# A change to a kernel

A Trainium2 kernel in raw Bass. Each change is traced through the code before it is run; then its result is given, and at the end why.

## The inputs

From the reference program:

~~~python
kernel_name = 'mk_adj_preln_d2_adj_r2_608ef7'
_drawn_inputs = setup_inputs
def setup_inputs(seed: int=0):
    np.random.seed(seed)
    _w = jnp.asarray
    def _rec_inputs():
        import jax
        import jax.numpy as jnp
        _gk = jax.random.key(seed)
        x = -0.0002928 + 1 * jax.random.normal(jax.random.fold_in(_gk, 1), (4096, 256), jnp.float32)
        _a = jax.random.bernoulli(jax.random.fold_in(_gk, 2), 0.000976562, (4096, 4096))
        _a = jnp.logical_or(_a, jnp.swapaxes(_a, -1, -2))
        _a = jnp.logical_or(_a, jnp.eye(4096, dtype=bool))
        _af = _a.astype(jnp.float32)
        adj = _af
        return (x, adj)
    x, adj = _rec_inputs()
    def _L0_gnn_setup():
        import jax, jax.numpy as jnp
        import numpy as np
        N = 4096
        D = 256
        L = 2
        NEG_SLOPE = 0.01
        def _gat_layer(x, W, adj):
            proj = x @ W
            Wh, Ws = jnp.split(proj, 2, axis=-1)
            scores = Wh @ Ws.T
            a = jax.nn.softmax(scores, axis=-1) * adj
            out = a @ Wh
            out = out + x
            return jax.nn.leaky_relu(out, NEG_SLOPE)
        key = jax.random.key(seed)
        k1, k2, k3 = jax.random.split(key, 3)
        inputs = jax.random.normal(k1, (N, D), dtype=jnp.float32)
        adj = jax.random.randint(k2, (N, N), 0, 2).astype(jnp.float32)
        W_stack = jax.random.normal(k3, (L, D, 2 * D), dtype=jnp.float32) * (1.0 / np.sqrt(D))
        return {'inputs': inputs, 'adj': adj, 'W_stack': W_stack}
    _L0_gnn_all = _L0_gnn_setup()
    _L0_gnn_in = {k: v for k, v in _L0_gnn_all.items() if k in ('W_stack',)}
    del _L0_gnn_all
    def _L1_gnn_setup():
        import jax, jax.numpy as jnp
        import numpy as np
        N = 4096
        IN_C = 256
        OUT_C = 256
        key = jax.random.key(seed)
        k1, k2, k3 = jax.random.split(key, 3)
        adj_matrix = jax.random.uniform(k1, (N, N), dtype=jnp.float32)
        x = jax.random.uniform(k2, (N, IN_C), dtype=jnp.float32)
        weight = jax.random.uniform(k3, (IN_C, OUT_C), dtype=jnp.float32) / 4 - 0.125
        return {'x': x, 'adj_matrix': adj_matrix, 'weight': weight}
    _L1_gnn_all = _L1_gnn_setup()
    _L1_gnn_in = {k: v for k, v in _L1_gnn_all.items() if k in ('weight',)}
    del _L1_gnn_all
    return {'x': x, 'adj': adj, 'L0_gnn_W_stack': _L0_gnn_in['W_stack'], 'L1_gnn_weight': _L1_gnn_in['weight']}
def setup_inputs(seed=0):
    import zlib
    import numpy as np
    out = dict(_drawn_inputs(seed))
    spreads = {}
    factors = {'L0_gnn_W_stack': 3.848}
    for name, (base, spread) in spreads.items():
        noise = np.random.default_rng([zlib.crc32(name.encode()), seed]).standard_normal(out[name].shape)
        drawn = base * np.exp(spread * noise) if base else spread * noise
        out[name] = jnp.asarray(drawn.astype(out[name].dtype))
    for name, factor in factors.items():
        out[name] = (out[name] * factor).astype(out[name].dtype)
    return out
~~~

## The kernel

This version passes the check below. Parts that the changes do not touch are left out, as marked.

~~~python
from contextlib import ExitStack
import concourse.bass as bass
from concourse import mybir
def gnn_kernel(nc, x, adj, w_stack, w_conv, out):
    f32 = mybir.dt.float32
    f32r = mybir.dt.float32r
    bf16 = mybir.dt.bfloat16
    ALU = mybir.AluOpType
    ACT = mybir.ActivationFunctionType
    AX = mybir.AxisListType
    ds = bass.ds
    P = 128
    N, D = x.shape
    LAYERS = w_stack.shape[0]
    TILES = N // P
    DH = D // P
    CW = 512
    CHUNKS = N // CW
    TPC = CW // P
    AW = 1024
    PIECES = N // AW
    CPP = AW // CW
    GROUPS = 4
    TPG = TILES // GROUPS
    EPS = 1e-5
    SLOPE = 0.01
    LEAD = 2
    COUNT_OWN_AT = (1, 3)
    COUNT_AT = (5, 7)
    COMPARE_AT = (0, 1, 3, 5)
# ... lines 31 to 33 left out
    with ctx:
        def sem(name):
            return ctx.enter_context(nc.semaphore(name))
        h_dram = nc.dram_tensor("h_dram", ((LAYERS + 1) * N, D), f32).ap()
        x1_dram = nc.dram_tensor("x1_dram", (N, D), f32).ap()
        adj_bf_dram = nc.dram_tensor("adj_bf_dram", (PIECES, N, AW), bf16).ap()
        wht_dram = nc.dram_tensor("wht_dram", (TILES * P, 2 * DH * P), f32).ap()
        def sb(name, shape, dt, scope=ctx):
            return scope.enter_context(nc.sbuf_tensor(name, shape, dt))
# ... lines 43 to 81 left out
        S = sb("S", [P, 2, N], f32, attn_scope)
# ... lines 83 to 85 left out
        x_in = sb("x_in", [P, 2, D], f32, attn_scope)
        x1_out = sb("x1_out", [P, 2, D], f32, attn_scope)
        adj_bf = sb("adj_bf", [P, 2, AW], bf16, attn_scope)
        chunk_max = sb("chunk_max", [P, 2, CHUNKS], f32, attn_scope)
        neg_max = sb("neg_max", [P, 2], f32, attn_scope)
        exp_sum = sb("exp_sum", [P, 2, CHUNKS], f32, attn_scope)
        row_sum = sb("row_sum", [P, 2], f32, attn_scope)
        inv_sum = sb("inv_sum", [P, 2], f32, attn_scope)
        attn_scope.close()
        layer_scope.close()
        conv_scope = ExitStack()
        x1 = sb("x1", [P, TILES, D], f32, conv_scope)
        adj_t = sb("adj_t", [P, 2, TILES, P], bf16, conv_scope)
        v_raw = sb("v_raw", [P, DH, D], f32, conv_scope)
        v_hi = sb("v_hi", [P, DH, D], f32r, conv_scope)
        v_lo = sb("v_lo", [P, DH, D], f32r, conv_scope)
        gch = sb("gch", [P, 2, TPC, D], f32, conv_scope)
        gt_hi = sb("gt_hi", [P, 2, DH, CW], f32r, conv_scope)
        gt_lo = sb("gt_lo", [P, 2, DH, CW], f32r, conv_scope)
        adj_tile = sb("adj_tile", [P, 2, N], f32, conv_scope)
        conv_y = sb("conv_y", [P, 3, D], f32, conv_scope)
        conv_out = sb("conv_out", [P, 2, D], f32, conv_scope)
        conv_scope.close()
        bank = [ctx.enter_context(nc.psum_tensor(f"bank{b}", [P, CW], f32)) for b in range(8)]
        SCORE_BANKS, TURN_BANKS, ACC_BANKS = bank[0:4], bank[4:6], bank[6:8]
        HT_BANKS, WH_BANKS, WS_BANKS, NAT_BANKS = bank[0:2], bank[2:4], bank[4:6], bank[6:8]
        G_BANKS = bank[2:4], bank[4:6]
        ident_zeroed, ident_ready = sem("ident_zeroed"), sem("ident_ready")
        x_landed = [sem(f"x_landed{g}") for g in range(GROUPS)]
        x1_landed = [sem(f"x1_landed{i}") for i in range(CHUNKS)]
        x1_ready, x1_stored = sem("x1_ready"), [sem(f"x1_stored{p}") for p in range(2)]
        stats_ready, tile_stats_ready = sem("stats_ready"), sem("tile_stats_ready")
        compared, bf_stored = sem("compared"), [sem(f"bf_stored{p}") for p in range(2)]
        inexact_row_ready, inexact_most_ready = sem("inexact_row_ready"), sem("inexact_most_ready")
        flag_ready = sem("flag_ready")
        adj_t_landed, adj_t_copied = [sem(f"adj_t_landed{p}") for p in range(2)], sem("adj_t_copied")
        radicand_ready, root_ready, ln_step = sem("radicand_ready"), sem("root_ready"), sem("ln_step")
        ln_coef_ready, h0_ready = sem("ln_coef_ready"), sem("h0_ready")
        w_landed, w_hi_ready, w_lo_ready = sem("w_landed"), sem("w_hi_ready"), sem("w_lo_ready")
        hch_landed = [sem(f"hch_landed{p}") for p in range(2)]
        ht_turned, ht_hi_ready, ht_lo_ready = sem("ht_turned"), sem("ht_hi_ready"), sem("ht_lo_ready")
        proj_made, proj_hi_ready, proj_lo_ready = sem("proj_made"), sem("proj_hi_ready"), sem("proj_lo_ready")
        nat_turned, nat_hi_copied, nat_lo_copied = sem("nat_turned"), sem("nat_hi_copied"), sem("nat_lo_copied")
        wt_stored = [sem(f"wt_stored{p}") for p in range(2)]
        wht_landed = [sem(f"wht_landed{p}") for p in range(2)]
        hres_landed = [sem(f"hres_landed{p}") for p in range(2)]
        adj_landed = [sem(f"adj_landed{q}") for q in range(PIECES)]
        scores_made, scores_copied, neg_max_ready = sem("scores_made"), sem("scores_copied"), sem("neg_max_ready")
        exp_done, masked, deg_counted = sem("exp_done"), sem("masked"), sem("deg_counted")
        turned, pt_hi_ready, pt_lo_ready = sem("turned"), sem("pt_hi_ready"), sem("pt_lo_ready")
        accumulated, acc_free = sem("accumulated"), sem("acc_free")
        row_sum_ready, inv_sum_ready, h_next_ready, tile_finished = sem("row_sum_ready"), sem("inv_sum_ready"), sem("h_next_ready"), sem("tile_finished")
        h_stored = [sem(f"h_stored{p}") for p in range(2)]
        v_landed, v_hi_ready, v_lo_ready = sem("v_landed"), sem("v_hi_ready"), sem("v_lo_ready")
        gch_ready, gt_turned = sem("gch_ready"), sem("gt_turned")
        gt_hi_ready, gt_lo_ready = sem("gt_hi_ready"), sem("gt_lo_ready")
        conv_proj_made, conv_proj_hi, conv_proj_lo = sem("conv_proj_made"), sem("conv_proj_hi"), sem("conv_proj_lo")
        adj_tile_landed = [sem(f"adj_tile_landed{p}") for p in range(2)]
        conv_step, conv_out_ready = sem("conv_step"), sem("conv_out_ready")
        out_stored = [sem(f"out_stored{p}") for p in range(2)]
        CONV = LAYERS * TILES
        H0_STORES = 16 * CHUNKS // 2
        PAIR = 2
        def first(i):
            return isinstance(i, int) and i == 0
        def rows(ap, start, tiles):
            return ap[ds(start, tiles * P), :].rearrange("(t p) d -> p t d", p=P)
        def three_passes(pe, acc, stationary, moving, start, stop):
            (s_hi, s_lo), (m_hi, m_lo) = stationary, moving
            pe.matmul(acc, s_hi, m_hi, start=start, stop=False)
            pe.matmul(acc, s_hi, m_lo, start=False, stop=False)
            return pe.matmul(acc, s_lo, m_hi, start=False, stop=stop)
        def by_adjacency(engine, exact, general):
            engine.wait_ge(flag_ready, 1)
            changed = engine.value_load(inexact_flag[0:1, 0:1], min_val=0, max_val=AW)
            with engine.If(changed == 0):
                exact()
            with engine.Else():
                general()
        block = ctx.enter_context(nc.Block())
        @block.sync
        def _(sp):
            for g in range(GROUPS):
                sp.dma_start(x_all[:, g * TPG:(g + 1) * TPG, :],
                             rows(x, g * TPG * P, TPG)).then_inc(x_landed[g], 16)
            with sp.Fori(0, LAYERS) as l:
                def load_chunk(i, par, i2=None):
                    if i2 is not None:
                        sp.wait_ge(h_stored[par], l * (16 * TILES // 2) + i2 * 16 + 16)
                    sp.dma_start(hch[:, par], rows(h_dram, l * N + i * CW, TPC)
                                 ).then_inc(hch_landed[par], 16)
                for p in range(2):
                    sp.wait_ge(h_stored[p], l * (H0_STORES - 16 + 16 * TILES // 2) + 16)
                    sp.wait_ge(x1_stored[p], l * (16 * TILES // 2) + 16)
                sp.dma_start(w_raw[:], w_rows[ds(l * D, D), :].rearrange("(k p) n -> p k n", p=P)
                             ).then_inc(w_landed, 16)
                def load_adj(t, q):
                    sp.dma_start(adj_ring[:, q, :], adj[ds(t * P, P), q * AW:(q + 1) * AW]
                                 ).then_inc(adj_landed[q], 16)
                def load_wht(t, par):
                    sp.dma_start(wht[:, par].rearrange("p a b n -> p (a b n)").bitcast(f32),
                                 wht_dram[ds(t * P, P), :]).then_inc(wht_landed[par], 16)
                def load_hres(t, par):
                    sp.dma_start(h_res[:, par, :], h_dram[ds(l * N + t * P, P), :]
                                 ).then_inc(hres_landed[par], 16)
                    sp.dma_start(x_in[:, par, :], x[ds(t * P, P), :]).then_inc(hres_landed[par], 16)
                def store_bf(t, q):
                    sp.wait_ge(deg_counted, (l * TILES + t) * CHUNKS + (q + 1) * CPP)
                    sp.dma_start(adj_bf_dram[q, ds(t * P, P), :], adj_bf[:, q % 2, :]
                                 ).then_inc(bf_stored[q % 2], 16)
                def store_wt(i, par):
                    sp.wait_ge(proj_hi_ready, (l * CHUNKS + i) * 4 + DH)
                    sp.wait_ge(proj_lo_ready, (l * CHUNKS + i) * 4 + DH)
                    for part, tile in enumerate((wt_hi, wt_lo)):
                        for half in range(DH):
                            col = (part * DH + half) * P
                            sp.dma_start(
                                wht_dram[ds(i * CW, CW), col:col + P].rearrange("(t p) n -> p t n", p=P),
                                tile[:, par, half, :].bitcast(f32).rearrange("p (t n) -> p t n", n=P)
                            ).then_inc(wt_stored[par], 16)
                for par in range(2):
                    load_chunk(par, par)
                for q in range(PIECES):
                    load_adj(0, q)
                def proj_step(i, par, i2, more):
                    store_wt(i, par)
                    if more:
                        sp.wait_ge(ht_turned, (l * CHUNKS + i) * DH + DH)
                        load_chunk(i + 2, par, i2 + 1)
                with sp.Fori(0, CHUNKS // 2 - 1) as i2:
                    for par in range(2):
                        proj_step(i2 * 2 + par, par, i2, True)
                for par in range(2):
                    proj_step(CHUNKS - PAIR + par, par, None, False)
                for p in range(2):
                    sp.wait_ge(wt_stored[p], (l + 1) * (16 * 2 * DH * CHUNKS // 2))
                for par in range(2):
                    load_wht(par, par)
                sp.wait_ge(scores_made, l * (TILES * CHUNKS) + 1)
                load_hres(0, 0)
                for q in range(2):
                    store_bf(0, q)
                def ahead(t, par, more):
                    g = l * TILES + t
                    if more:
                        sp.wait_ge(scores_made, g * CHUNKS + CHUNKS)
                        load_wht(t + 2, par)
                    for q in range(PIECES):
                        sp.wait_ge(compared, g * CHUNKS + (q + 1) * CPP)
                        load_adj(t + 1, q)
                        if q == 1:
# ... lines 237 to 241 left out
                    store_bf(t + 1, 1)
                with sp.Fori(0, TILES // 2 - 1) as t2:
                    for par in range(2):
                        ahead(t2 * 2 + par, par, True)
                ahead(TILES - PAIR, 0, False)
                for q in range(2, PIECES):
                    store_bf(TILES - 1, q)
# ... lines 249 to 251 left out
            def load_x1(i):
                sp.dma_start(x1[:, i * TPC:(i + 1) * TPC, :], rows(x1_dram, i * CW, TPC)
                             ).then_inc(x1_landed[i], 16)
            load_x1(0)
            sp.dma_start(v_raw[:], w_conv.rearrange("(k p) n -> p k n", p=P)).then_inc(v_landed, 16)
            for i in range(1, CHUNKS - 1):
                load_x1(i)
            def load_turned(t, par, q):
                sp.dma_start_transpose(adj_t[:, par, q * AW // P:(q + 1) * AW // P, :],
                                       adj_bf_dram[q, ds(t * P, P), :]).then_inc(adj_t_landed[par], 16)
# ... lines 262 to 272 left out
            def conv_exact():
                with sp.Fori(0, TILES // 2 - 1) as t2:
                    for par in range(2):
                        for q in range(PIECES):
                            sp.wait_ge(adj_t_copied, (t2 * 2 + par) * PIECES + q + 1)
                            load_turned(t2 * 2 + par + PAIR, par, q)
            def conv_general():
                for par in range(2):
                    sp.dma_start(adj_tile[:, par, :], adj[par * P:(par + 1) * P, :]
                                 ).then_inc(adj_tile_landed[par], 16)
                with sp.Fori(0, TILES // 2 - 1) as t2:
                    for par in range(2):
                        sp.wait_ge(turned, (CONV + t2 * 2 + par) * CHUNKS + CHUNKS)
                        sp.dma_start(adj_tile[:, par, :], adj[ds((t2 * 2 + par + PAIR) * P, P), :]
                                     ).then_inc(adj_tile_landed[par], 16)
            by_adjacency(sp, conv_exact, conv_general)
# ... lines 289 to 291 left out
        def _(pool):
            pool.memset(ident[:], 0.0).then_inc(ident_zeroed, 1)
            pool.wait_ge(ident_zeroed, 1)
            pool.affine_select(out=ident[:], in_=ident[:], compare_op=ALU.not_equal, fill=1.0, base=0,
                               pattern=[[-1, P]], channel_multiplier=1).then_inc(ident_ready, 1)
            with pool.Fori(0, LAYERS) as l:
                with pool.Fori(0, TILES // 2) as t2:
                    for par in range(2):
                        g = l * TILES + t2 * 2 + par
# ... lines 301 to 312 left out
        def _(act):
            for g in range(GROUPS):
# ... lines 315 to 318 left out
                for par in range(2):
                    chunk = g * 2 + par
                    with act.Fori(chunk * TPC, (chunk + 1) * TPC) as t:
                        act.activation(x_all[:, ds(t, 1), :], x_all[:, ds(t, 1), :], ACT.Relu,
                                       bias=ln_bias[:, ds(t, 1)], scale=ln_scale[:, ds(t, 1)]
# ... lines 324 to 329 left out
            def turned_hi(n, par):
                act.wait_ge(turned, n + 1)
                act.copy(pt_hi[:, par, :], TURN_BANKS[par][:, :]).then_inc(pt_hi_ready, 1)
            with act.Fori(0, LAYERS) as l:
                act.wait_ge(w_landed, (l + 1) * 16)
                act.copy(w_hi[:], w_raw[:]).then_inc(w_hi_ready, 1)
                def ht_hi_part(i, par):
                    for half in range(DH):
                        act.wait_ge(ht_turned, (l * CHUNKS + i) * DH + half + 1)
                        act.copy(ht_hi[:, par, half, :], HT_BANKS[half][:, :]).then_inc(ht_hi_ready, 1)
                def proj_hi_part(i, par, i2, m):
                    act.wait_ge(proj_made, (l * CHUNKS + i) * 4 + m + 1)
                    if m < DH:
                        if m == 0 and not first(i2):
                            act.wait_ge(wt_stored[par], (l * (CHUNKS // 2) + i2) * (16 * 2 * DH))
                        act.copy(wt_hi[:, par, m, :], WH_BANKS[m][:, :]).then_inc(proj_hi_ready, 1)
                    else:
                        act.copy(ws_hi[:, m - DH, ds(i * CW, CW)], WS_BANKS[m - DH][:, :]
                                 ).then_inc(proj_hi_ready, 1)
                def proj_step(i, par, i2, more):
                    for m in range(3):
                        proj_hi_part(i, par, i2, m)
                    if more:
                        ht_hi_part(i + 1, 1 - par)
                    for b in range(2):
                        act.wait_ge(nat_turned, (l * CHUNKS + i) * 4 + b + 1)
                        act.copy(wh_hi[:, ds(i * TPC + 2 * b, 2), :],
                                 NAT_BANKS[b][:, :].rearrange("p (t d) -> p t d", d=D)
                                 ).then_inc(nat_hi_copied, 1)
                    proj_hi_part(i, par, i2, 3)
                ht_hi_part(0, 0)
                for par in range(2):
                    proj_step(par, par, 0, True)
                with act.Fori(1, CHUNKS // 2 - 1) as i2:
                    for par in range(2):
                        proj_step(i2 * 2 + par, par, i2, True)
                for par in range(2):
                    proj_step(CHUNKS - PAIR + par, par, CHUNKS // 2 - 1, par == 0)
                def exp_chunk(t, par, c):
                    g = l * TILES + t
                    if c == 0:
                        act.wait_ge(neg_max_ready, g + 1)
                    s = S[:, par, c * CW:(c + 1) * CW]
                    act.activation(s, s, ACT.Exp, bias=neg_max[:, par:par + 1],
                                   accum_out=exp_sum[:, par, c:c + 1]).then_inc(exp_done, 1)
                def count_degree(t, q):
                    g = l * TILES + t
                    act.wait_ge(adj_landed[q], (g + 1) * 16)
                    if not (first(t) and q < 2):
                        act.wait_ge(compared, g * CHUNKS + (q - 1) * CPP)
                        act.wait_ge(bf_stored[q % 2], g * (16 * PIECES // 2) + (q // 2) * 16)
                    act.activation(adj_bf[:, q % 2, :], adj_ring[:, q, :], ACT.Copy,
                                   accum_out=deg_part[:, ds(t, 1), q:q + 1]
                                   ).then_inc(deg_counted, CPP)
                def store_h(t, par):
                    act.wait_ge(h_next_ready, l * TILES + t + 1)
                    act.dma_start(h_dram[ds((l + 1) * N + t * P, P), :], h_next[:, par, :]
                                  ).then_inc(h_stored[par], 16)
                    act.wait_ge(x1_ready, l * TILES + t + 1)
                    act.dma_start(x1_dram[ds(t * P, P), :], x1_out[:, par, :]).then_inc(x1_stored[par], 16)
                def step(t, par, more, before):
                    n = (l * TILES + t) * CHUNKS
                    for c in range(CHUNKS):
                        if c < CHUNKS - 1:
                            turned_hi(n + c + 1, (c + 1) % 2)
                        elif more:
                            turned_hi(n + CHUNKS, 0)
                        if c < 4:
                            exp_chunk(t, par, c + 4)
                        if more and c >= 6:
                            exp_chunk(t + 1, 1 - par, 2 * (c - 6))
                            exp_chunk(t + 1, 1 - par, 2 * (c - 6) + 1)
                        if more and c in COUNT_AT:
                            count_degree(t + 1, COUNT_AT.index(c))
                        if c in COUNT_OWN_AT:
                            count_degree(t, 2 + COUNT_OWN_AT.index(c))
                        if c == 2 and before:
                            store_h(t - 1, 1 - par)
                act.wait_ge(scores_made, l * (TILES * CHUNKS) + 1)
                for q in range(2):
                    count_degree(0, q)
                for c in range(4):
                    exp_chunk(0, 0, c)
                turned_hi(l * TILES * CHUNKS, 0)
                for par in range(2):
                    step(par, par, True, par == 1)
                with act.Fori(1, TILES // 2 - 1) as t2:
                    for par in range(2):
                        step(t2 * 2 + par, par, True, True)
                for par in range(2):
                    step(TILES - PAIR + par, par, par == 0, True)
                act.wait_ge(compared, (l + 1) * (TILES * CHUNKS))
                for p in range(2):
                    act.wait_ge(bf_stored[p], (l + 1) * (16 * TILES * PIECES // 2))
                act.wait_ge(x1_ready, (l + 1) * TILES)
                store_h(TILES - 1, 1)
            def normalise(i, par):
                for j in range(TPC):
                    act.activation(gch[:, par, j, :], x1[:, ds(i * TPC + j, 1), :], ACT.Relu,
                                   bias=ln_bias[:, ds(i * TPC + j, 1)],
                                   scale=ln_scale[:, ds(i * TPC + j, 1)]).then_inc(gch_ready, 1)
            act.wait_ge(radicand_ready, GROUPS + 1)
            act.activation(root[:], radicand[:], ACT.Sqrt).then_inc(root_ready, 1)
            act.wait_ge(ln_coef_ready, GROUPS + 1)
            for i in range(CHUNKS - 1):
                act.wait_ge(x1_landed[i], 16)
                if i == 0:
                    normalise(0, 0)
            act.wait_ge(v_landed, 16)
            act.copy(v_hi[:], v_raw[:]).then_inc(v_hi_ready, 1)
            def gt_hi_part(i, par):
                for half in range(DH):
                    act.wait_ge(gt_turned, i * DH + half + 1)
                    act.copy(gt_hi[:, par, half, :], HT_BANKS[half][:, :]).then_inc(gt_hi_ready, 1)
            def conv_proj_step(i, par, more):
                if more:
                    normalise(i + 1, 1 - par)
                    gt_hi_part(i + 1, 1 - par)
                for b in range(2):
                    act.wait_ge(conv_proj_made, i * 2 + b + 1)
                    act.copy(wh_hi[:, ds(i * TPC + 2 * b, 2), :],
                             G_BANKS[par][b][:, :].rearrange("p (t d) -> p t d", d=D)).then_inc(conv_proj_hi, 1)
            gt_hi_part(0, 0)
            with act.Fori(0, CHUNKS // 2 - 1) as i2:
                for par in range(2):
                    conv_proj_step(i2 * 2 + par, par, True)
            act.wait_ge(x1_landed[CHUNKS - 1], 16)
            for par in range(2):
                conv_proj_step(CHUNKS - PAIR + par, par, par == 0)
            def store_out(t, par):
                act.wait_ge(conv_out_ready, t + 1)
                act.dma_start(out[ds(t * P, P), :], conv_out[:, par, :]).then_inc(out_stored[par], 16)
            def copy_turned(t, par, t2, q):
                if q == 0:
                    act.wait_ge(adj_t_landed[par], (t2 + 1) * (16 * PIECES))
                act.wait_ge(accumulated, CONV * CHUNKS + (t * PIECES + q - 1) * CPP)
                act.copy(pt[:, q % 2].rearrange("p a (j n) -> p (a j) n", n=P),
                         adj_t[:, par, q * AW // P:(q + 1) * AW // P, :]).then_inc(adj_t_copied, 1)
            def exact_step(t, par, t2, more, before):
                for q in range(PIECES):
                    copy_turned(t, par, t2, q)
                    if q == 2 and before:
                        store_out(t - 1, 1 - par)
            def general_step(t, par, t2, more, before):
                for c in range(CHUNKS):
                    if c < CHUNKS - 1 or more:
                        turned_hi((CONV + t) * CHUNKS + c + 1, (c + 1) % 2)
                    if c == 3 and before:
                        store_out(t - 1, 1 - par)
            def over_tiles(step):
                for par in range(2):
                    step(par, par, 0, True, par == 1)
                with act.Fori(1, TILES // 2 - 1) as t2:
                    for par in range(2):
                        step(t2 * 2 + par, par, t2, True, True)
                for par in range(2):
                    step(TILES - PAIR + par, par, TILES // 2 - 1, par == 0, True)
                store_out(TILES - 1, 1)
            def conv_general():
                turned_hi(CONV * CHUNKS, 0)
                over_tiles(general_step)
            by_adjacency(act, lambda: over_tiles(exact_step), conv_general)
        @block.vector
        def _(dve):
            done = [0]
            def ln_link(ins):
                done[0] += 1
                ins.then_inc(ln_step, 1)
                dve.wait_ge(ln_step, done[0])
            def coefficients(n, tiles, conv):
                mean_e, mean_o, sq_e, sq_o = (stats[:, tiles, s] for s in (1, 4, 2, 5))
                var = variance[:, tiles]
                ln_link(dve.tensor_tensor(mean2[:, tiles], mean_e, mean_o, ALU.add))
                ln_link(dve.tensor_tensor(var, mean_e, mean_o, ALU.subtract))
                ln_link(dve.scalar_tensor_tensor(var, var, D / 4, var, ALU.mult, ALU.mult))
                ln_link(dve.tensor_tensor(var, var, sq_e, ALU.add))
                ln_link(dve.tensor_tensor(var, var, sq_o, ALU.add))
                kinds = slice(0, 2) if conv else slice(0, 1)
                if conv:
                    degree = radicand[:, 1, tiles]
                    ln_link(dve.tensor_reduce(degree, deg_part[:, tiles, :], AX.X, ALU.add))
                    ln_link(dve.tensor_scalar(degree, degree, 1.0, None, ALU.add))
                dve.tensor_scalar(radicand[:, 0, tiles], var, 1.0 / D, EPS, ALU.mult, ALU.add).then_inc(radicand_ready, 1)
                dve.wait_ge(radicand_ready, n)
                dve.wait_ge(root_ready, n)
                r, a, f = inv_root[:, kinds, tiles], radicand[:, kinds, tiles], root[:, kinds, tiles]
                ln_link(dve.reciprocal(r, f))
                ln_link(dve.scalar_tensor_tensor(f, r, -0.5, r, ALU.mult, ALU.mult))
                ln_link(dve.tensor_tensor(f, f, a, ALU.mult))
                ln_link(dve.scalar_tensor_tensor(r, f, 1.5, r, ALU.add, ALU.mult))
                if conv:
                    ln_link(dve.tensor_tensor(ln_scale[:, tiles], inv_root[:, 0, tiles], inv_root[:, 1, tiles],
                                              ALU.mult))
                else:
                    ln_link(dve.tensor_copy(ln_scale[:, tiles], inv_root[:, 0, tiles]))
                dve.scalar_tensor_tensor(ln_bias[:, tiles], mean2[:, tiles], -0.5, ln_scale[:, tiles], ALU.mult,
                                         ALU.mult).then_inc(ln_coef_ready, 1)
            for g in range(GROUPS):
                dve.wait_ge(x_landed[g], 16)
                with dve.Fori(g * TPG, (g + 1) * TPG) as t:
                    dve.bn_stats(stats[:, ds(t, 1), :], x_all[:, ds(t, 1), :]).then_inc(stats_ready, 1)
                dve.wait_ge(stats_ready, (g + 1) * TPG)
                coefficients(g + 1, slice(g * TPG, (g + 1) * TPG), False)
            dve.memset(inexact[:, 0:PIECES], 0.0).then_inc(acc_free, 2)
# ... lines 534 to 536 left out
            def turned_lo(n, par):
                dve.wait_ge(turned, n + 1)
                dve.wait_ge(pt_hi_ready, n + 1)
                dve.tensor_tensor(pt_lo[:, par, :], TURN_BANKS[par][:, :], pt_hi[:, par, :].bitcast(f32),
                                  ALU.subtract).then_inc(pt_lo_ready, 1)
            with dve.Fori(0, LAYERS) as l:
                dve.wait_ge(w_landed, (l + 1) * 16)
                dve.wait_ge(w_hi_ready, l + 1)
                dve.tensor_tensor(w_lo[:], w_raw[:], w_hi[:].bitcast(f32), ALU.subtract).then_inc(w_lo_ready, 1)
                def ht_lo_part(i, par):
                    for half in range(DH):
                        dve.wait_ge(ht_hi_ready, (l * CHUNKS + i) * DH + half + 1)
                        dve.tensor_tensor(ht_lo[:, par, half, :], HT_BANKS[half][:, :],
                                          ht_hi[:, par, half, :].bitcast(f32), ALU.subtract
                                          ).then_inc(ht_lo_ready, 1)
                def proj_lo_part(i, par, m):
                    dve.wait_ge(proj_hi_ready, (l * CHUNKS + i) * 4 + m + 1)
                    if m < DH:
                        dst, src, hi = wt_lo[:, par, m, :], WH_BANKS[m], wt_hi[:, par, m, :]
                    else:
                        dst, src, hi = (ws_lo[:, m - DH, ds(i * CW, CW)], WS_BANKS[m - DH],
                                        ws_hi[:, m - DH, ds(i * CW, CW)])
                    dve.tensor_tensor(dst, src[:, :], hi.bitcast(f32), ALU.subtract).then_inc(proj_lo_ready, 1)
                def proj_step(i, par, more):
                    for m in range(3):
                        proj_lo_part(i, par, m)
                    if more:
                        ht_lo_part(i + 1, 1 - par)
                    for b in range(2):
                        dve.wait_ge(nat_turned, (l * CHUNKS + i) * 4 + 2 + b + 1)
                        dve.tensor_copy(wh_lo[:, ds(i * TPC + 2 * b, 2), :],
                                        WH_BANKS[b][:, :].rearrange("p (t d) -> p t d", d=D)
                                        ).then_inc(nat_lo_copied, 1)
                    proj_lo_part(i, par, 3)
                ht_lo_part(0, 0)
                with dve.Fori(0, CHUNKS // 2 - 1) as i2:
                    for par in range(2):
                        proj_step(i2 * 2 + par, par, True)
                for par in range(2):
                    proj_step(CHUNKS - PAIR + par, par, par == 0)
                def copy_scores(t, par, c):
                    n = (l * TILES + t) * CHUNKS + c
                    dve.wait_ge(scores_made, n + 1)
                    dve.tensor_scalar(S[:, par, c * CW:(c + 1) * CW], SCORE_BANKS[c % 4][:, :], 1.0, None,
                                      ALU.mult, ALU.max, accum_out=chunk_max[:, par, c:c + 1]
                                      ).then_inc(scores_copied, 1)
                    if c == CHUNKS - 1:
                        dve.wait_ge(scores_copied, n + 1)
                        dve.tensor_reduce(neg_max[:, par:par + 1], chunk_max[:, par, :], AX.X, ALU.max,
                                          negate=True).then_inc(neg_max_ready, 1)
                def sum_rows(t, par):
                    g = l * TILES + t
                    dve.wait_ge(exp_done, (g + 1) * CHUNKS)
                    dve.tensor_reduce(row_sum[:, par:par + 1], exp_sum[:, par, :], AX.X, ALU.add
                                      ).then_inc(row_sum_ready, 1)
                    dve.wait_ge(row_sum_ready, g + 1)
                    dve.reciprocal(inv_sum[:, par:par + 1], row_sum[:, par:par + 1]).then_inc(inv_sum_ready, 1)
# ... lines 594 to 611 left out
                def compare(t, q):
                    n = (l * TILES + t) * CHUNKS + (q + 1) * CPP
                    dve.wait_ge(deg_counted, n)
                    dve.wait_ge(masked, n)
                    piece = adj_ring[:, q, :]
                    dve.scalar_tensor_tensor(piece, piece, 1.0, adj_bf[:, q % 2, :], ALU.mult, ALU.not_equal,
                                             accum_out=inexact[:, ds(t * PIECES + q, 1)]
                                             ).then_inc(compared, CPP)
# ... lines 620 to 638 left out
                turned_lo(l * TILES * CHUNKS, 0)
                for t in range(2 * PAIR):
                    step(t, t % 2, t // 2, 2, t > 0)
                with dve.Fori(2, TILES // 2 - 1) as t2:
                    for par in range(2):
                        step(t2 * 2 + par, par, t2, 2, True)
                for par in range(2):
                    step(TILES - PAIR + par, par, TILES // 2 - 1, 1 - par, True)
                finish_tile(TILES - 1, 1, TILES // 2 - 1)
            dve.wait_ge(tile_finished, LAYERS * TILES + 1)
            coefficients(GROUPS + 1, slice(0, TILES), True)
            dve.wait_ge(v_hi_ready, 1)
            dve.tensor_tensor(v_lo[:], v_raw[:], v_hi[:].bitcast(f32), ALU.subtract).then_inc(v_lo_ready, 1)
# ... lines 652 to 655 left out
            def gt_lo_part(i, par):
                for half in range(DH):
                    dve.wait_ge(gt_hi_ready, i * DH + half + 1)
                    dve.tensor_tensor(gt_lo[:, par, half, :], HT_BANKS[half][:, :],
                                      gt_hi[:, par, half, :].bitcast(f32), ALU.subtract
                                      ).then_inc(gt_lo_ready, 1)
            def conv_proj_step(i, par, more):
                if more:
                    gt_lo_part(i + 1, 1 - par)
                for b in range(2):
                    dve.wait_ge(conv_proj_hi, i * 2 + b + 1)
                    dve.tensor_tensor(wh_lo[:, ds(i * TPC + 2 * b, 2), :],
                                      G_BANKS[par][b][:, :].rearrange("p (t d) -> p t d", d=D),
                                      wh_hi[:, ds(i * TPC + 2 * b, 2), :].bitcast(f32),
                                      ALU.subtract).then_inc(conv_proj_lo, 1)
            gt_lo_part(0, 0)
            with dve.Fori(0, CHUNKS // 2 - 1) as i2:
                for par in range(2):
                    conv_proj_step(i2 * 2 + par, par, True)
            for par in range(2):
                conv_proj_step(CHUNKS - PAIR + par, par, par == 0)
            def finish_out(t, par, t2):
                dve.wait_ge(accumulated, (CONV + t + 1) * CHUNKS)
# ... lines 679 to 691 left out
            def exact_step(t, par, t2, more, before):
                if before:
                    finish_out(t - 1, 1 - par, t2 if par else t2 - 1)
            def general_step(t, par, t2, more, before):
                for c in range(CHUNKS):
                    if c < CHUNKS - 1 or more:
                        turned_lo((CONV + t) * CHUNKS + c + 1, (c + 1) % 2)
                    if c == 1 and before:
                        finish_out(t - 1, 1 - par, t2 if par else t2 - 1)
            def over_tiles(step):
                for t in range(2 * PAIR):
                    step(t, t % 2, t // 2, True, t > 0)
                with dve.Fori(2, TILES // 2 - 1) as t2:
                    for par in range(2):
                        step(t2 * 2 + par, par, t2, True, True)
                for par in range(2):
                    step(TILES - PAIR + par, par, TILES // 2 - 1, par == 0, True)
                finish_out(TILES - 1, 1, TILES // 2 - 1)
            def conv_general():
                turned_lo(CONV * CHUNKS, 0)
                over_tiles(general_step)
            by_adjacency(dve, lambda: over_tiles(exact_step), conv_general)
        @block.tensor
        def _(pe):
            def turn(par, c, src):
                b = c % 2
                for j in range(TPC):
                    ins = pe.transpose(TURN_BANKS[b][:, j * P:(j + 1) * P],
                                       src[:, par, c * CW + j * P:c * CW + (j + 1) * P], ident[:])
                ins.then_inc(turned, 1)
            def multiply(n, par, c, g):
                if c == 0:
                    pe.wait_ge(acc_free, g + 1)
                pe.wait_ge(pt_lo_ready, n + 1)
                b = c % 2
                for j in range(TPC):
                    k = c * TPC + j
                    col = slice(j * P, (j + 1) * P)
                    ins = three_passes(pe, ACC_BANKS[par][:, 0:D],
                                       (pt_hi[:, b, col], pt_lo[:, b, col]),
                                       (wh_hi[:, k, :], wh_lo[:, k, :]), k == 0, k == TILES - 1)
                ins.then_inc(accumulated, 1)
            pe.wait_ge(ident_ready, 1)
            with pe.Fori(0, LAYERS) as l:
                def turn_h(i, par, i2):
                    pe.wait_ge(hch_landed[par], (l * (CHUNKS // 2) + i2 + 1) * 16)
                    if not first(i):
                        pe.wait_ge(ht_lo_ready, (l * CHUNKS + i) * DH)
                    for half in range(DH):
                        for j in range(TPC):
                            ins = pe.transpose(HT_BANKS[half][:, j * P:(j + 1) * P],
                                               hch[:, par, j, half * P:(half + 1) * P], ident[:])
                        ins.then_inc(ht_turned, 1)
                def project(i, par, m):
                    dst = (WH_BANKS + WS_BANKS)[m]
                    for half in range(DH):
                        col = slice(m * P, (m + 1) * P)
                        ins = three_passes(pe, dst[:, :], (w_hi[:, half, col], w_lo[:, half, col]),
                                           (ht_hi[:, par, half, :], ht_lo[:, par, half, :]),
                                           half == 0, half == DH - 1)
                    ins.then_inc(proj_made, 1)
                def turn_wh(i, par, part, tile, banks):
                    for b in range(2):
                        for jj in range(2):
                            j = 2 * b + jj
                            for half in range(DH):
                                ins = pe.transpose(banks[b][:, jj * D + half * P:jj * D + (half + 1) * P],
                                                   tile[:, par, half, j * P:(j + 1) * P].bitcast(f32), ident[:])
                        ins.then_inc(nat_turned, 1)
                def proj_step(i, par, i2, more):
                    G = l * CHUNKS + i
# ... lines 763 to 770 left out
                    if more:
                        turn_h(i + 1, 1 - par, i2 + par)
                    if not first(i):
                        pe.wait_ge(nat_hi_copied, G * 2)
# ... lines 775 to 781 left out
                for par in range(2):
                    proj_step(par, par, 0, True)
                with pe.Fori(1, CHUNKS // 2 - 1) as i2:
                    for par in range(2):
                        proj_step(i2 * 2 + par, par, i2, True)
                for par in range(2):
                    proj_step(CHUNKS - PAIR + par, par, CHUNKS // 2 - 1, par == 0)
                def make_scores(t, par, c, t2, wait=True):
                    n = (l * TILES + t) * CHUNKS + c
                    if wait:
# ... lines 792 to 822 left out
                    make_scores(1, 1, c, 0)
                n0 = l * TILES * CHUNKS
                pe.wait_ge(masked, n0 + 1)
                turn(0, 0, S)
                with pe.Fori(0, TILES // 2 - 1) as t2:
                    for par in range(2):
                        step(t2 * 2 + par, par, t2, 2)
                for par in range(2):
                    step(TILES - PAIR + par, par, TILES // 2 - 1, 1 - par)
            def turn_g(i, par):
                pe.wait_ge(gch_ready, (i + 1) * TPC)
                if not first(i):
                    pe.wait_ge(gt_lo_ready, i * DH)
                for half in range(DH):
                    for j in range(TPC):
                        ins = pe.transpose(HT_BANKS[half][:, j * P:(j + 1) * P],
                                           gch[:, par, j, half * P:(half + 1) * P], ident[:])
                    ins.then_inc(gt_turned, 1)
            def conv_proj_step(i, par, more):
                if more:
                    turn_g(i + 1, 1 - par)
                pe.wait_ge(gt_lo_ready, (i + 1) * DH)
                if not (isinstance(i, int) and i < 2):
                    pe.wait_ge(conv_proj_lo, (i - 1) * 2)
                for j in range(TPC):
                    for half in range(DH):
                        col = slice(j * P, (j + 1) * P)
                        ins = three_passes(pe, G_BANKS[par][j // 2][:, (j % 2) * D:(j % 2 + 1) * D],
                                           (gt_hi[:, par, half, col], gt_lo[:, par, half, col]),
                                           (v_hi[:, half, :], v_lo[:, half, :]), half == 0, half == DH - 1)
                    if j % 2:
                        ins.then_inc(conv_proj_made, 1)
            turn_g(0, 0)
            pe.wait_ge(v_lo_ready, 1)
            for par in range(2):
                conv_proj_step(par, par, True)
            with pe.Fori(1, CHUNKS // 2 - 1) as i2:
                for par in range(2):
                    conv_proj_step(i2 * 2 + par, par, True)
            for par in range(2):
                conv_proj_step(CHUNKS - PAIR + par, par, par == 0)
            def multiply_exact(t, par, q):
                if q == 0:
                    pe.wait_ge(acc_free, CONV + t + 1)
                pe.wait_ge(adj_t_copied, t * PIECES + q + 1)
                acc = ACC_BANKS[par][:, 0:D]
                for j in range(AW // P):
                    k = q * (AW // P) + j
                    turned_tile = pt[:, q % 2, j // TPC, (j % TPC) * P:(j % TPC + 1) * P]
                    pe.matmul(acc, turned_tile, wh_hi[:, k, :], start=k == 0, stop=False)
                    ins = pe.matmul(acc, turned_tile, wh_lo[:, k, :], start=False, stop=k == TILES - 1)
                ins.then_inc(accumulated, CPP)
            def exact_step(t, par, t2, more):
                for q in range(PIECES):
                    multiply_exact(t, par, q)
            def general_step(t, par, t2, more):
                n = (CONV + t) * CHUNKS
                for c in range(CHUNKS):
                    if c < CHUNKS - 1:
                        turn(par, c + 1, adj_tile)
                    elif more:
                        pe.wait_ge(adj_tile_landed[1 - par], (t2 + par + 1) * 16)
                        turn(1 - par, 0, adj_tile)
                    multiply(n + c, par, c, CONV + t)
            def over_tiles(step):
                with pe.Fori(0, TILES // 2 - 1) as t2:
                    for par in range(2):
                        step(t2 * 2 + par, par, t2, True)
                for par in range(2):
                    step(TILES - PAIR + par, par, TILES // 2 - 1, par == 0)
            def conv_exact():
                pe.wait_ge(conv_proj_lo, 2 * CHUNKS)
                over_tiles(exact_step)
            def conv_general():
                pe.wait_ge(adj_tile_landed[0], 16)
                turn(0, 0, adj_tile)
                pe.wait_ge(conv_proj_lo, 2 * CHUNKS)
                over_tiles(general_step)
            by_adjacency(pe, conv_exact, conv_general)
_INS = ['x', 'adj', 'L0_gnn_W_stack', 'L1_gnn_weight']
def kernel(**inputs):
    import numpy as _np
    import concourse.bacc as _bacc
    from concourse import mybir as _mybir
    from concourse.bass_utils import run_bass_kernel_spmd as _run
    nc = _bacc.Bacc("TRN2", target_bir_lowering=False, num_devices=1)
    arrays, args = {}, []
    for name in _INS:
        a = _np.ascontiguousarray(inputs[name])
        arrays[f"in_{name}_dram"] = a
        args.append(nc.dram_tensor(f"in_{name}_dram", a.shape, _mybir.dt.from_np(a.dtype), kind="ExternalInput").ap())
    shape = inputs['x'].shape
    out = nc.dram_tensor("out_dram", shape, _mybir.dt.float32, kind="ExternalOutput").ap()
    gnn_kernel(nc, *args, out)
    r = _run(nc, [arrays], core_ids=[0])
    return r.results[0]["out_dram"]
~~~

## The check

Each version is built for the chip and then run in the instruction-level simulator with its race detector on. The run must end, and the outputs must be finite and agree with the reference within bounds. A version can fail by a data race, a semaphore race, a deadlock, NaN or inf, wrong values, a read of memory that it has not written, or a refusal by the build. The simulator fills memory that was never written with NaN and refuses most reads of bytes that still belong to an earlier tile.

## Change 1, to the kernel above

~~~diff
--- before.py
+++ after.py
@@ -158,7 +158,7 @@
         def by_adjacency(engine, exact, general):
             engine.wait_ge(flag_ready, 1)
             changed = engine.value_load(inexact_flag[0:1, 0:1], min_val=0, max_val=AW)
-            with engine.If(changed == 0):
+            with engine.If(changed == 1):
                 exact()
             with engine.Else():
                 general()
~~~

### Trace

1. The diff has one hunk, in `by_adjacency`: `changed == 0` becomes `changed == 1`. The helper is called by sp, act, dve and pe, so all four take the same new test. It touches the register loaded from `inexact_flag`. It indirectly selects the code using `adj_tile`, `adj_tile_landed`, `turned`, `pt_hi_ready`, `pt_lo_ready`, `TURN_BANKS` and `ACC_BANKS`, or the code using `adj_t` and `adj_t_copied`.

2. Which branch runs? `_af = _a.astype(jnp.float32)` makes adj exactly 0.0 or 1.0. `count_degree` copies it to bf16, which holds both values exactly. `compare` applies `ALU.not_equal` between the fp32 piece and the bf16 copy, so every `inexact` count is 0. The lines that reduce it to `inexact_flag` are left out, but the printed test `changed == 0 -> exact` treats 0 as "nothing changed". With 0 loaded, `changed == 1` is false on all four engines, and all enter `general()`. The engines agree, so no engine waits for a partner in the other branch.

3. Do the counts in the general path fit? The attention phase leaves `turned`, `pt_hi_ready`, `pt_lo_ready` and `accumulated` at CONV*CHUNKS = CONV*8. PE's first `turn(0, 0, adj_tile)` makes `turned` CONV*8+1, and act's `turned_hi(CONV * CHUNKS, 0)` waits for exactly that. dve's `turned_lo` then waits for the matching `pt_hi_ready`, and `multiply` for `pt_lo_ready` n+1. The counts fit.

4. `adj_tile_landed`: tiles 0 and 1 load without a `turned` wait. At t=0 PE waits parity 1 for 16; at t=1 it waits parity 0 for (0+1+1)*16 = 32, which is tile 2's load, issued after `turned` reaches (CONV+0)*8+8. At t=30 it waits parity 1 for (15+0+1)*16 = 256, the sixteenth load. No deadlock here, and no overwrite of a half still being turned.

5. Steady state of the turn banks: step c issues `turn(c+1)` after `multiply(c-1)`, which waited `pt_lo_ready` for chunk c-1, the previous reader of that bank. `pt_hi[(c+1)%2]` is rewritten only after `turned` for c+1. PE issued that after the matmuls of c-1, and the Trainium skill on TensorE states that matmuls complete in program order. The loop itself closes.

6. Entry to the loop: what occupies the first turn bank? `TURN_BANKS = bank[4:6]`, while `G_BANKS = bank[2:4], bank[4:6]`. So `TURN_BANKS[0]` is bank 4, which is also `G_BANKS[1][0]`. The last projection, `conv_proj_step(7, 1, False)`, writes banks 4 and 5. Act reads bank 4 after `conv_proj_made` 15 into `wh_hi`, and dve reads it after `conv_proj_hi` 15, raising `conv_proj_lo` to 15.

7. Does PE wait for those reads before `turn(0, 0, adj_tile)`? Its last wait in the projection is `conv_proj_lo, (i - 1) * 2` with i=7, that is 12: chunks 0 to 5 only. Then come `flag_ready` 1, `adj_tile_landed[0]` 16, and the turn. `pe.wait_ge(conv_proj_lo, 2 * CHUNKS)` stands after the turn. In `conv_exact` the same wait comes first.

8. Can either earlier wait carry the order? sp's `conv_general` issues the adj_tile loads with no printed wait after `flag_ready`. sp's preceding lines are partly left out, and so are the lines raising `flag_ready`. No printed wait of sp names `conv_proj_hi` or `conv_proj_lo`. A load landing early therefore lets PE transpose into bank 4 right after its own chunk 7 matmuls, while act's copy and dve's subtract of that bank are pending. Four transposes cover all 512 columns, so the bytes overlap as well as the bank.

9. The Trainium skill on PSUM says a TensorE write and a ScalarE or VectorE read of one bank and quadrant at once raise a collision. Even apart from the same instant, the write-after-read has no edge. A late reader would put adjacency values into `wh_hi` tiles 28 and 29.

10. Remaining places: `adj_tile` overlays older scopes, and whether every old reader precedes `flag_ready` rests on lines left out. `ACC_BANKS` are banks 6 and 7, guarded by `acc_free`. Numerically, the three-pass product over 0/1 tiles equals the exact result to fp32 accuracy.

11. Weighing: the general path is sound in counts and arithmetic, but its first transpose into bank 4 is unordered with the act and dve reads of projection chunk 7. Wrong values would be a consequence on an unlucky schedule; the missing order exists on every schedule. The forecast is a data race on PSUM bank 4.

Verdict before the run: it fails with a data race (chance of passing: 9 in 100).

### Result

The version failed with a data race.

~~~text
PsumBankConflict: PSUM bank conflict (core 0): PE WRITE(bank4) and the earlier Activation READ(bank4) both use PSUM bank 4, partitions 0-31, and nothing orders them: the earlier instruction is Activation instruction #1647 and engine PE is only synchronized with Activation instructions through #1644.
Prior Instruction I-2110 : ACT TensorCopy wait:S[conv_proj_made]>=15 out=[dt.float32r@wh_hi_set+7168:[[8192, 128], [1, 512]]] in=[dt.float32@bank4_set:[[512, 128], [1, 512]]]  update:S[conv_proj_hi]++1
Current Instruction I-6482 :  PE Matmult wait:S[adj_tile_landed0]>=16 out=[dt.float32@bank4_set:[[512, 128], [1, 128]]] in=[dt.float32@ident_set:[[128, 128], [1, 128]], dt.float32@adj_tile_set:[[8192, 128], [1, 128]]] start_tensor_calc=True stop_tensor_calc=True is_transpose=True tile_size=(128, 128) tile_position=(0, 0) 
~~~

## Trying a fix

Steps 6 to 8 found this. I-2110, with `conv_proj_made` at 15, is act's copy of chunk 7 from bank 4; I-6482 is the first transpose of `turn(0, 0, adj_tile)`. The wait for `conv_proj_lo` 16 must precede that turn, covering both readers and both turn banks.

~~~diff
--- before.py
+++ after.py
@@ -895,7 +895,7 @@
                 over_tiles(exact_step)
             def conv_general():
+                pe.wait_ge(conv_proj_lo, 2 * CHUNKS)
                 pe.wait_ge(adj_tile_landed[0], 16)
                 turn(0, 0, adj_tile)
-                pe.wait_ge(conv_proj_lo, 2 * CHUNKS)
                 over_tiles(general_step)
             by_adjacency(pe, conv_exact, conv_general)
~~~

`conv_proj_lo` 16 comes after dve's last subtract, and each subtract waited for act's copy through `conv_proj_hi`, so banks 4 and 5 are both free. No deadlock arises, since those reads precede the branch on act and dve and need no transpose. The general path stays selected and its counts close. The remaining risk is the overlay of `adj_tile` on older buffers, whose last readers may rest on left-out waits. Chance of passing: 84 in 100.

The patched version passed the check.

The run confirms the order on bank 4 and met no fault in the rest of the general path, though the patched version was not run on a chip. The patch cures the fault. For bank 4 alone a count of 15 would do, since dve reads bank 4 before bank 5. Bank 5 was already covered, because the wait for 16 stood before the turn that writes it. The patched kernel keeps the changed test, which would take the exact branch where the flag is 1; these inputs do not try that. The forecast's "need no transpose" holds only for those of `adj_tile`: the reads need `turn_g`'s transposes, which PE issues earlier. The risk named under `adj_tile` rested on left-out waits.

## Why change 1 failed

The deciding rule comes from the message: two engines' accesses to one PSUM bank and the same partitions need an order between them. The Trainium skill's PSUM page says that such accesses at the same time raise a collision, and that colliding reads mostly get wrong data. A run on a chip could end so if the two meet in time. Before the change the test chose `conv_exact`, whose matmuls write only `ACC_BANKS`.

The trace in hindsight. The verdict was right. Steps 6 and 7 decided it, and both hold. The result settles step 8's doubt about left-out sp lines: none carried the order, since PE knew of act only through #1644. Step 3's starting counts rest on the left-out attention step, and step 2's flag on left-out reduction lines; the message, naming the general path's transpose, confirms that branch. Step 10's doubt about older readers under `adj_tile` is not named by the message; the patched version still takes the general branch and met no fault there in the simulator.

To carry over. When a changed test sends a kernel into a branch the inputs had never run, check that branch's first write to each PSUM bank against the last accesses of other engines to the same bank and partitions, under any name, and whether an order on them stands before that write.
